# A change to a kernel

A Trainium2 kernel in Tile for eight cores. Each change is traced through the code before it is run; then its result is given, and at the end why.

## The inputs

From the reference program:

~~~python
kernel_name = 'mk_recurrent_d2_jaxref_r8_4f5700'
~~~

The reference program's inputs, by name, type and shape, before any split over the cores:

~~~text
L0_attn_x: bfloat16 [16, 256, 128]
L0_attn_Wq: bfloat16 [128, 512]
L0_attn_Wk: bfloat16 [128, 512]
L0_attn_Wv: bfloat16 [128, 128]
L0_attn_Wg: bfloat16 [128, 128]
L0_attn_Wgk1: bfloat16 [128, 16]
L0_attn_Wgk2: bfloat16 [16, 512]
L0_attn_bgk2: bfloat16 [512]
L0_attn_Wo: bfloat16 [128, 128]
L0_attn_gnw: bfloat16 [32]
L0_ffn_Wg: bfloat16 [8, 128]
L0_ffn_W1: bfloat16 [8, 512, 128]
L0_ffn_b1: bfloat16 [8, 512]
L0_ffn_Wo: bfloat16 [128, 256]
L0_ffn_bo: bfloat16 [128]
L1_attn_w_qkv: bfloat16 [128, 384]
L1_attn_w_proj: bfloat16 [128, 128]
L1_ffn_router_w: bfloat16 [16, 128]
L1_ffn_router_bias: bfloat16 [16]
L1_ffn_bank_mag: bfloat16 [16, 128, 256]
L1_ffn_bank_freq: bfloat16 [16, 128, 256]
L1_ffn_bank_phase: bfloat16 [16, 256]
L1_ffn_bank_down: bfloat16 [16, 256, 128]
L1_ffn_norm_w: bfloat16 [128]
~~~

## The kernel

This version passes the check below. Parts that the changes do not touch are left out, as marked.

~~~python
from concourse import mybir
import concourse.bass as bass
from concourse.libnrt import PhysicalAddress, get_dma_mask_from_physical, logical_to_physical_core_id
F32 = mybir.dt.float32
BF = mybir.dt.bfloat16
U32 = mybir.dt.uint32
ACT = mybir.ActivationFunctionType
ALU = mybir.AluOpType
AX = mybir.AxisListType
def input_shard_spec():
    return {"L0_attn_x": (("core_a", "core_b", "hbm"), None, None)}
def bc(ap, axis, n):
    u = ap.unsqueeze(axis)
    shp = list(u.shape)
    shp[axis] = n
    return u.to_broadcast(shp)
def route(logical, node):
    rank = logical % 8
    me, root = (logical_to_physical_core_id(lg, node) for lg in (logical, logical - rank))
    return rank, root, get_dma_mask_from_physical(me, root)
def kernel(tc, ins, outs):
    nc = tc.nc
    out = outs[0]
    V, S, G, T = nc.vector, nc.scalar, nc.gpsimd, nc.tensor
    mm = T.matmul
    PI2 = 6.283185307179586
    MAGIC = 12582912.0
    F16 = mybir.dt.float16
    ENG = mybir.EngineType
    with (
        tc.sbuf_pool(name="const", bufs=1) as cp,
        tc.sbuf_pool(name="work", bufs=1) as wp,
        tc.sbuf_pool(name="roll", bufs=3) as rp,
        tc.psum_pool(name="ps", bufs=3) as pp,
        tc.psum_pool(name="pf", bufs=3) as pf,
        tc.psum_pool(name="pl", bufs=2) as pl,
    ):
        def ps(shape, dt=F32, name="ps"):
            return pp.tile(shape, dt, name=name, tag="A")
        def psf(shape, dt=F32, name="psf"):
            return pf.tile(shape, dt, name=name, tag="F")
        def psl(shape, dt=F32, name="psl"):
            return pl.tile(shape, dt, name=name, tag="L")
        x_sb = cp.tile([128, 4, 128], BF, name="x_sb")
        nc.sync.dma_start(out=x_sb[:], in_=ins["L0_attn_x"][:, :, :].rearrange("b (t p) d -> p (b t) d", p=128))
        wgk1 = cp.tile([128, 16], BF, name="wgk1")
        nc.scalar.dma_start(out=wgk1[:], in_=ins["L0_attn_Wgk1"][:, :])
        wgk2 = cp.tile([17, 512], BF, name="wgk2")
        nc.scalar.dma_start(out=wgk2[0:16, :], in_=ins["L0_attn_Wgk2"][:, :])
        nc.scalar.dma_start(out=wgk2[16:17, :], in_=ins["L0_attn_bgk2"][:].unsqueeze(0))
        gw = cp.tile([8, 128], BF, name="gw")
        nc.sync.dma_start(out=gw[:], in_=ins["L0_ffn_Wg"][:, :])
        w1t = wp.tile([128, 1, 4096], BF, name="w1t", tag="t8d")
        nc.sync.dma_start_transpose(out=w1t[:], in_=ins["L0_ffn_W1"][:, :, :].rearrange("e h d -> (e h) d"))
        stack = cp.tile([89, 128], BF, name="stack")
# ... lines 56 to 59 left out
        nc.sync.dma_start(
            out=stack[56:57, :].rearrange("o (r q) -> o r q", r=4),
            in_=bc(ins["L0_attn_gnw"][:].unsqueeze(0), 1, 4),
        )
        w1a = wp.tile([128, 8, 256], BF, name="w1a", tag="ev0")
        b1t = wp.tile([128, 8, 256], BF, name="b1t", tag="ev1")
        wq = cp.tile([128, 512], BF, name="wq")
        nc.scalar.dma_start(out=wq[:], in_=ins["L0_attn_Wq"][:, :])
        wk = cp.tile([128, 512], BF, name="wk")
        nc.scalar.dma_start(out=wk[:], in_=ins["L0_attn_Wk"][:, :])
        wvg = cp.tile([128, 256], BF, name="wvg")
        nc.sync.dma_start(out=wvg[:, 0:128], in_=ins["L0_attn_Wv"][:, :])
        nc.sync.dma_start(out=wvg[:, 128:256], in_=ins["L0_attn_Wg"][:, :])
        wot = cp.tile([128, 2, 128], BF, name="wot")
        nc.sync.dma_start_transpose(out=wot[:], in_=ins["L0_ffn_Wo"][:, :])
        wo_a = cp.tile([128, 128], BF, name="wo_a")
        nc.sync.dma_start(out=wo_a[:], in_=ins["L0_attn_Wo"][:, :])
        nc.sync.dma_start(out=b1t[:], in_=ins["L0_ffn_b1"][:, 0:256].partition_broadcast(128))
        bo_bc = cp.tile([128, 128], BF, name="bo_bc")
        nc.sync.dma_start(out=bo_bc[:], in_=ins["L0_ffn_bo"][:].partition_broadcast(128))
        wqkv = cp.tile([128, 384], BF, name="wqkv")
        nc.sync.dma_start(out=wqkv[:], in_=ins["L1_attn_w_qkv"][:, :])
        wpr = cp.tile([128, 128], BF, name="wpr")
        nc.sync.dma_start(out=wpr[:], in_=ins["L1_attn_w_proj"][:, :])
        rb_bc = cp.tile([128, 16], BF, name="rb_bc")
        nc.sync.dma_start(out=rb_bc[:], in_=ins["L1_ffn_router_bias"][:].partition_broadcast(128))
        nw_bc = cp.tile([128, 128], BF, name="nw_bc")
        nc.sync.dma_start(out=nw_bc[:], in_=ins["L1_ffn_norm_w"][:].partition_broadcast(128))
        S.preload_act_table_set("softplus")
        idf = cp.tile([128, 128], F32, name="idf")
        G.memset(idf[:], 0.0)
        G.affine_select(out=idf[:], in_=idf[:], pattern=[[-1, 128]], compare_op=ALU.not_equal, fill=1.0, base=0, channel_multiplier=1)
        idb = cp.tile([128, 128], BF, name="idb")
        G.tensor_copy(idb[:], idf[:])
        mhalf = cp.tile([128, 16], F32, name="mhalf")
        G.memset(mhalf[:], -0.5)
        spread = cp.tile([128, 128], BF, name="spread")
        G.memset(spread[:], 1.0 / 16384)
        cen = cp.tile([128, 128], BF, name="cen")
        V.tensor_scalar(out=cen[:], in0=idf[:], scalar1=-1.0 / 128, scalar2=None, op0=ALU.add)
        wm = cp.tile([128, 512], BF, name="wm")
        zer = rp.tile([128, 512], BF, name="zer", tag="cs")
        G.memset(zer[:], 0.0)
        V.memset(wm[:], 1.0)
        lrT = wp.tile([17, 512], BF, name="lrT")
        G.memset(lrT[:], 1.0)
        def rsqrt_dve(x, yi, a):
            V.tensor_scalar(out=yi[:], in0=x[:].bitcast(mybir.dt.int32), scalar1=1, scalar2=None, op0=ALU.logical_shift_right)
            V.tensor_scalar(out=yi[:], in0=yi[:], scalar1=-1.0, scalar2=float(0x5F3759DF), op0=ALU.mult, op1=ALU.add)
            yf = yi[:].bitcast(F32)
            for _ in range(2):
                V.tensor_tensor(a[:], yf, yf, ALU.mult)
                V.scalar_tensor_tensor(out=a[:], in0=a[:], scalar=0.5, in1=x[:], op0=ALU.mult, op1=ALU.mult)
                V.scalar_tensor_tensor(out=yf, in0=a[:], scalar=1.5, in1=yf, op0=ALU.subtract, op1=ALU.mult)
            return yf
        def rsqrt_pool(dst, src, n, mul, add):
            G.tensor_scalar(out=dst, in0=src, scalar1=mul, scalar2=add, op0=ALU.mult, op1=ALU.add)
            G.tensor_tensor(dst, dst, mhalf[:, 0:n], ALU.pow)
        def layernorm(src, dst, tiles, name, mid=None):
            n = len(tiles)
            st = wp.tile([128, n, 6], F32, name=name + "st")
            mv = wp.tile([128, n, 2], F32, name=name + "mv")
            rs = wp.tile([128, n], F32, name=name + "rs")
# ... lines 123 to 131 left out
        def top2(sc, nt, n, io, name, mask=None):
            v8 = wp.tile([128, nt, 8], F32, name=name + "v8")
            i8 = wp.tile([128, nt, 8], U32, name=name + "i8")
            for t in range(nt):
                V.max(out=v8[:, t, :], in_=sc[:, t, :])
            for t in range(nt):
                V.max_index(out=i8[:, t, :], in_max=v8[:, t, :], in_values=sc[:, t, :])
            m = wp.tile([128, nt, n], F32, name=name + "m")
            o1 = wp.tile([128, nt, n], F32, name=name + "o1")
            iob = bc(io[:], 1, nt)
            V.tensor_tensor(o1[:], iob, i8[:, :, 0:1].to_broadcast([128, nt, n]), ALU.is_equal)
            V.tensor_tensor(m[:], iob, i8[:, :, 1:2].to_broadcast([128, nt, n]), ALU.is_equal)
            V.tensor_tensor(m[:] if mask is None else mask, m[:], o1[:], ALU.add)
            return v8, m, o1
        ms = tc.manual_schedule(engines={ENG.PE, ENG.SP})
        same = all(route(lg, 0) == route(lg, 1) for lg in range(128))
        arms = 128 if same else 256
        def warm(n, w=512, pool=ps):
            junk = pool([128, 512], F32, "junk")
            for _ in range(n):
                mm(junk[:, 0:w], lhsT=wm[:, 0:128], rhs=wm[:, 0:w], start=True, stop=True)
        ms.__enter__()
        xn = wp.tile([128, 4, 128], BF, name="xn")
# ... lines 155 to 159 left out
        xnT = wp.tile([128, 512], BF, name="xnT")
        V.tensor_copy(xnT[:], xtp[:])
        cc = cp.tile([128, 128], BF, name="cc")
        G.memset(cc[:, 0:64], 1.0 / 16)
        G.memset(cc[:, 64:128], -1.0 / 16)
        G.affine_select(out=cc[:, 0:64], in_=cc[:, 0:64], pattern=[[-1, 64]], compare_op=ALU.is_gt, fill=0.0, base=0, channel_multiplier=1)
        G.affine_select(out=cc[:, 0:64], in_=cc[:, 0:64], pattern=[[0, 64]], compare_op=ALU.is_ge, fill=0.0, base=63, channel_multiplier=-1)
        G.affine_select(out=cc[:, 64:128], in_=cc[:, 64:128], pattern=[[1, 64]], compare_op=ALU.is_ge, fill=0.0, base=64, channel_multiplier=-1)
        G.affine_select(out=cc[:, 64:128], in_=cc[:, 64:128], pattern=[[0, 64]], compare_op=ALU.is_gt, fill=0.0, base=-63, channel_multiplier=1)
        cd = cp.tile([128, 2], BF, name="cd")
        G.memset(cd[:], -1.0 / 16)
        G.affine_select(out=cd[:, 0:1], in_=cd[:, 0:1], pattern=[[0, 1]], compare_op=ALU.is_gt, fill=0.0, base=-63, channel_multiplier=1)
        G.affine_select(out=cd[:, 1:2], in_=cd[:, 1:2], pattern=[[0, 1]], compare_op=ALU.is_ge, fill=0.0, base=63, channel_multiplier=-1)
        io8 = cp.tile([128, 8], F32, name="io8")
        G.iota(io8[:], pattern=[[1, 8]], base=0, channel_multiplier=0, allow_small_or_imprecise_dtypes=True)
        tri = cp.tile([128, 128], BF, name="tri")
        G.memset(tri[:], 1.0)
        G.affine_select(out=tri[:], in_=tri[:], pattern=[[1, 128]], compare_op=ALU.is_ge, fill=0.0, base=0, channel_multiplier=-1)
        utr = cp.tile([128, 128], BF, name="utr")
        G.memset(utr[:], 1.0)
        G.affine_select(out=utr[:], in_=utr[:], pattern=[[1, 128]], compare_op=ALU.is_gt, fill=0.0, base=0, channel_multiplier=-1)
        onesb = cp.tile([128, 128], BF, name="onesb")
        G.memset(onesb[:], 1.0)
        hm = cp.tile([128, 16], F32, name="hm")
        G.memset(hm[:], 1.0)
        G.affine_select(out=hm[:], in_=hm[:], pattern=[[-8, 16]], compare_op=ALU.is_ge, fill=0.0, base=0, channel_multiplier=1)
        G.affine_select(out=hm[:], in_=hm[:], pattern=[[8, 16]], compare_op=ALU.is_gt, fill=0.0, base=8, channel_multiplier=-1)
        hmb = cp.tile([128, 16], BF, name="hmb")
        G.tensor_copy(hmb[:], hm[:])
        io16 = cp.tile([128, 16], F32, name="io16")
        G.iota(io16[:], pattern=[[1, 16]], base=0, channel_multiplier=0, allow_small_or_imprecise_dtypes=True)
        iop = cp.tile([128, 1], F32, name="iop")
        G.iota(iop[:], pattern=[[0, 1]], base=1, channel_multiplier=1, allow_small_or_imprecise_dtypes=True)
        ior = cp.tile([128, 128, 16], BF, name="ior")
        G.iota(ior[:], pattern=[[1, 128], [0, 16]], base=1, channel_multiplier=0, allow_small_or_imprecise_dtypes=True)
        va = wp.tile([128, 4, 16, 9], BF, name="va")
        G.memset(va[:], 1.0)
        warm(2)
        lrp = ps([16, 512], F32, "lrp")
        mm(lrp[:], lhsT=wgk1[:], rhs=xnT[:], start=True, stop=True)
        S.activation(lrT[0:16, :], lrp[:], ACT.Copy)
        gtp = psf([128, 8], BF, "gtp")
        T.transpose(gtp[:], gw[:], idb[0:8, 0:8])
        gateT = cp.tile([128, 8], BF, name="gateT")
# ... lines 204 to 208 left out
        sp = wp.tile([128, 4, 512], BF, name="sp")
# ... lines 210 to 213 left out
        gl = wp.tile([128, 4, 8], F32, name="gl")
# ... lines 215 to 218 left out
        zs = wp.tile([128, 4], F32, name="zs")
        V.tensor_reduce(out=zs[:], in_=gl[:], axis=AX.X, op=ALU.add)
        V.tensor_tensor(gm[:], gm[:], gl[:], ALU.mult)
        s2 = wp.tile([128, 4], F32, name="s2")
        V.tensor_reduce(out=s2[:], in_=gm[:], axis=AX.X, op=ALU.add)
        den = wp.tile([128, 4], F32, name="den")
        V.scalar_tensor_tensor(out=den[:], in0=zs[:], scalar=1e-9, in1=s2[:], op0=ALU.mult, op1=ALU.add)
        V.reciprocal(den[:], den[:])
        csum = wp.tile([128, 4], F32, name="csum")
        V.tensor_tensor(csum[:], s2[:], den[:], ALU.mult)
        comb = wp.tile([128, 4, 8], F32, name="comb")
        V.scalar_tensor_tensor(out=comb[:], in0=gm[:], scalar=0.5, in1=bc(den[:], 2, 8), op0=ALU.mult, op1=ALU.mult)
        stT = cp.tile([128, 89], F32, name="stT")
        ph = cp.tile([128, 32], F32, name="ph")
        wo_s = cp.tile([128, 128], BF, name="wo_s")
        b1h = cp.tile([128, 32], F32, name="b1h")
        def small_weights():
            stp = ps([128, 89], BF, "stp")
            T.transpose(stp[:], stack[:], idb[0:89, 0:89])
            V.tensor_copy(stT[:], stp[:])
            V.tensor_scalar(out=ph[:], in0=stT[:, 24:56], scalar1=0.1 + PI2 / 4, scalar2=1.0 / PI2, op0=ALU.add, op1=ALU.mult)
            V.tensor_scalar(out=wo_s[:], in0=wo_a[:], scalar1=stT[:, 56:57], scalar2=0.5, op0=ALU.mult, op1=ALU.mult)
            V.tensor_scalar(out=b1h[:], in0=stT[:, 57:89], scalar1=0.5, scalar2=None, op0=ALU.mult)
        xnT1 = wp.tile([128, 512], BF, name="xnT1")
        V.tensor_scalar(out=xnT1[:], in0=xnT[:], scalar1=1.0, scalar2=None, op0=ALU.add)
        def fold(k):
            wv = w1t[:, 0, :].rearrange("p (e j) -> p e j", e=8)[:, 2 * k : 2 * k + 2, 0:256]
            wbp = psf([128, 2, 256], F32, "wbp")
            mm(wbp[:], lhsT=cen[:], rhs=wv, start=True, stop=False)
            mm(wbp[:], lhsT=spread[:], rhs=b1t[:, 2 * k : 2 * k + 2, :], start=False, stop=True)
            S.activation(w1a[:, 2 * k : 2 * k + 2, :], wbp[:], ACT.Copy)
        cb = wp.tile([128, 4, 8, 128], BF, name="cb", tag="t8c")
        def combine_rows():
            cbp = ps([32, 128], F32, "cbp")
            T.transpose(cbp[:], comb[:].rearrange("p t e -> p (t e)"), idf[:])
            cbt = wp.tile([32, 128], BF, name="cbt")
            V.tensor_copy(cbt[:], cbp[:])
            cdr = nc.dram_tensor("comb_scratch", [32, 128], BF, kind="Internal")
            nc.sync.dma_start(out=cdr[:, :], in_=cbt[:])
            for t in range(4):
                nc.sync.dma_start(out=cb[:, t, :, :], in_=cdr[t * 8 : t * 8 + 8, :].partition_broadcast(128))
        dcp = ps([128, 8], F32, "dcp")
        for s in range(2):
            for h in range(4):
                o = dcp[:, s * 4 + h : s * 4 + h + 1]
                mm(o, lhsT=sp[:, 2 * s, h * 128 : (h + 1) * 128], rhs=cd[:, 0:1], start=True, stop=False)
                mm(o, lhsT=sp[:, 2 * s + 1, h * 128 : (h + 1) * 128], rhs=cd[:, 1:2], start=False, stop=True)
        dec = wp.tile([128, 8], F32, name="dec")
        S.activation(dec[:], dcp[:], ACT.Exp)
        gla_ = wp.tile([128, 4, 4, 512], BF, name="gla", tag="pt16")
        ep, em, qi, ki = (gla_[:, i] for i in range(4))
        ko = wp.tile([128, 4, 256], BF, name="ko")
        v_sb = wp.tile([128, 4, 128], BF, name="v_sb")
        sg = wp.tile([128, 4, 128], BF, name="sg")
        on = wp.tile([128, 4, 128], BF, name="on")
        oT = wp.tile([128, 512], BF, name="oT")
        s0 = wp.tile([128, 4, 128], F32, name="s0", tag="f2b")
        aT = {k: wp.tile([128, 8, 128], BF, name="aT" + k) for k in ("00", "01", "11")}
        def gla(s):
            cs = slice(s * 256, s * 256 + 256)
            ts = slice(2 * s, 2 * s + 2)
            for h in range(4):
                gq = ps([128, 2, 256], F32, "gq")
                for u in range(2):
                    mm(gq[:, 0, u * 128 : (u + 1) * 128], lhsT=sp[:, 2 * s + u, h * 128 : (h + 1) * 128], rhs=cc[:], start=True, stop=True)
                mm(gq[:, 1, :], lhsT=wq[:, h * 128 : (h + 1) * 128], rhs=xnT[:, cs], start=True, stop=True)
                S.activation(ep[:, h, cs], gq[:, 0, :], ACT.Exp)
# ... lines 286 to 289 left out
                V.tensor_tensor(ki[:, h, cs], kp[:], em[:, h, cs], ALU.mult)
                V.tensor_scalar(out=ko[:, h, s * 128 : (s + 1) * 128], in0=ki[:, h, s * 256 : s * 256 + 128], scalar1=dec[:, s * 4 + h : s * 4 + h + 1], scalar2=None, op0=ALU.mult)
                yield
            vgp = psf([128, 2, 256], F32, "vgp")
            for u in range(2):
                t = 2 * s + u
                mm(vgp[:, u, :], lhsT=xnT[:, t * 128 : (t + 1) * 128], rhs=wvg[:], start=True, stop=True)
            S.activation(v_sb[:, ts, :], vgp[:, :, 0:128], ACT.Copy)
            S.activation(sg[:, ts, :], vgp[:, :, 128:256], ACT.Tanh, scale=0.5)
            V.scalar_tensor_tensor(out=sg[:, ts, :], in0=sg[:, ts, :], scalar=1.0, in1=vgp[:, :, 128:256], op0=ALU.add, op1=ALU.mult)
            op = psl([128, 2, 128], F32, "op")
            yield
            b0 = slice(s * 256, s * 256 + 128)
            b1 = slice(s * 256 + 128, s * 256 + 256)
            for kind in ("00", "11", "01"):
                ap_ = ps([128, 4, 128], F32, "ap" + kind)
# ... lines 306 to 309 left out
                if kind == "00":
                    V.tensor_tensor(dst, ap_[:], bc(tri[:], 1, 4), ALU.mult)
                    continue
                S.activation(dst, ap_[:], ACT.Copy)
                if kind == "11":
                    G.affine_select(out=dst, in_=dst, pattern=[[0, 4], [1, 128]], compare_op=ALU.is_ge, fill=0.0, base=0, channel_multiplier=-1)
            yield
            for h in range(4):
                i = s * 4 + h
                hc = slice(h * 32, (h + 1) * 32)
                mm(op[:, 0, hc], lhsT=aT["00"][:, i, :], rhs=v_sb[:, 2 * s, hc], start=True, stop=True)
                mm(op[:, 1, hc], lhsT=aT["01"][:, i, :], rhs=v_sb[:, 2 * s, hc], start=True, stop=False)
                mm(op[:, 1, hc], lhsT=aT["11"][:, i, :], rhs=v_sb[:, 2 * s + 1, hc], start=False, stop=True)
            op8 = op[:].rearrange("p t (h v) -> p (t h) v", v=32)
            osq = rp.tile([128, 8, 32], F32, name="osq", tag="fs", bufs=2)
            S.activation(osq[:], op8, ACT.Square)
            oss = rp.tile([128, 8], F32, name="oss", bufs=2)
            V.tensor_reduce(out=oss[:], in_=osq[:], axis=AX.X, op=ALU.add)
            ors = rp.tile([128, 8], F32, name="ors", bufs=2)
            V.tensor_scalar(out=oss[:], in0=oss[:], scalar1=1.0 / 32, scalar2=1e-5 * 128.0, op0=ALU.mult, op1=ALU.add)
            oyi = rp.tile([128, 8], mybir.dt.int32, name="oyi", bufs=2)
            ors = rsqrt_dve(oss, oyi, ors)
            V.tensor_tensor(on[:, ts, :].rearrange("p t (h v) -> p (t h) v", v=32), op8, bc(ors, 2, 32), ALU.mult)
            V.tensor_tensor(on[:, ts, :], on[:, ts, :], sg[:, ts, :], ALU.mult)
            yield
            otp = psf([128, 256], BF, "otp")
            for u in range(2):
                T.transpose(otp[:, u * 128 : (u + 1) * 128], on[:, 2 * s + u, :], idb[:])
            S.activation(oT[:, cs], otp[:], ACT.Copy)
            yield
            s0p = psf([128, 2, 128], F32, "s0p")
            for u in range(2):
                mm(s0p[:, u, :], lhsT=oT[:, cs][:, u * 128 : (u + 1) * 128], rhs=wo_s[:], start=True, stop=True)
            S.activation(s0[:, ts, :], s0p[:], ACT.Copy)
            yield
        f0l = {}
        def ffn(s):
            cs = slice(s * 256, s * 256 + 256)
            f0l[s] = psl([128, 2, 128], F32, "f0p")
            ths, ggs = {}, {}
            def gate_half(e):
                bp = psf([128, 2, 256], F32, "bp")
                ths[e] = rp.tile([128, 2, 256], BF, name="th", tag="tm", bufs=8)
                for c in range(2):
                    i = e * 4 + 2 + c
                    mm(bp[:, c, :], lhsT=w1t[:, 0, i * 128 : (i + 1) * 128], rhs=xnT[:, cs], start=True, stop=True)
                for c in range(2):
                    i = e * 4 + 2 + c
                    S.activation(ths[e][:, c, :], bp[:, c, :], ACT.Tanh, scale=0.5, bias=b1h[:, i : i + 1])
            xcs = {}
            def scaled(e):
                xcs[e] = rp.tile([128, 2, 128], BF, name="xc")
                G.tensor_tensor(xcs[e][:], xnT1[:, cs].rearrange("p (t n) -> p t n", t=2), cb[:, 2 * s : 2 * s + 2, e, :], ALU.mult)
            def linear_half(e):
                xc = xcs.pop(e)
                ap_ = ps([128, 2, 256], F32, "ap")
                for c in range(2):
                    mm(ap_[:, c, :], lhsT=w1a[:, e, c * 128 : (c + 1) * 128], rhs=xc[:].rearrange("p t n -> p (t n)"), start=True, stop=True)
                ggs[e] = rp.tile([128, 2, 256], BF, name="gg")
                V.scalar_tensor_tensor(out=ggs[e][:], in0=ths.pop(e)[:], scalar=1.0, in1=ap_[:], op0=ALU.add, op1=ALU.mult)
            def down0(e):
                gg = ggs.pop(e)
                for c in range(2):
                    for u in range(2):
                        mm(f0l[s][:, u, :], lhsT=gg[:, c, u * 128 : (u + 1) * 128], rhs=wot[:, c, :], start=(e == 0 and c == 0 and u == 0), stop=(e == 7 and c == 1), skip_group_check=True)
            for e in range(10):
                if e < 8:
                    scaled(e)
                    gate_half(e)
                if 1 <= e < 9:
                    linear_half(e - 1)
                if e >= 2:
                    down0(e - 2)
                yield
        x1 = wp.tile([128, 4, 128], F32, name="x1")
        x1p = wp.tile([128, 4, 128], F32, name="x1p")
        xdr = nc.dram_tensor("x1_scratch", [512, 128], F32, kind="Internal")
        rdr = nc.dram_tensor("rank_scratch", [16, 512], BF, kind="Internal")
        xm = wp.tile([128, 4, 128], F32, name="xm")
        xmb = wp.tile([128, 4, 128], BF, name="xmb")
        xmT = wp.tile([128, 512], BF, name="xmT")
        qT2 = wp.tile([128, 512], BF, name="qT2")
        kT2 = wp.tile([128, 512], BF, name="kT2")
        rmb = wp.tile([128, 4, 16], BF, name="rmb")
        rk = wp.tile([128, 4, 16], BF, name="rk")
        rkf = wp.tile([128, 4, 16], F32, name="rkf")
        wtb = wp.tile([128, 4, 16], BF, name="wtb")
        rT = wp.tile([16, 512], BF, name="rT")
        rbc = wp.tile([128, 16, 512], BF, name="rbc", tag="t16")
        P = wp.tile([128, 4, 128, 16], BF, name="P")
        pT = wp.tile([128, 16, 512], BF, name="pT", tag="pt16")
        def kmv(h):
            V.tensor_scalar(out=km[:, h, 256:512], in0=kT2[:, 256:512], scalar1=hm[:, h : h + 1], scalar2=None, op0=ALU.mult)
        top = {}
        def l1a(s):
            cs = slice(s * 256, s * 256 + 256)
            ts = slice(2 * s, 2 * s + 2)
            f0p = f0l[s]
            f0 = rp.tile([128, 2, 128], F32, name="f0", tag="fs", bufs=2)
            t0 = rp.tile([128, 2, 128], F32, name="t0", tag="yv", bufs=2)
            for u in range(2):
                V.scalar_tensor_tensor(out=f0[:, u, :], in0=bo_bc[:], scalar=csum[:, 2 * s + u : 2 * s + u + 1], in1=f0p[:, u, :], op0=ALU.mult, op1=ALU.add)
            yield
            S.activation(t0[:], f0[:], ACT.Tanh, scale=0.5)
            yield
            V.tensor_tensor(f0[:], f0[:], s0[:, ts, :], ALU.mult)
            V.scalar_tensor_tensor(out=t0[:], in0=t0[:], scalar=1.0, in1=f0[:], op0=ALU.add, op1=ALU.mult)
            V.scalar_tensor_tensor(out=x1[:, ts, :], in0=t0[:], scalar=0.5, in1=x_sb[:, ts, :], op0=ALU.mult, op1=ALU.add)
            st = wp.tile([128, 2, 6], F32, name=f"ln1st{s}")
            mv = wp.tile([128, 2, 2], F32, name=f"ln1mv{s}")
            rs = wp.tile([128, 2], F32, name=f"ln1rs{s}")
# ... lines 421 to 433 left out
                T.transpose(xmp[:, u * 128 : (u + 1) * 128], xm[:, 2 * s + u, :], idf[:])
            yield
            xmT32 = rp.tile([128, 256], F32, name="xmT32", tag="yv", bufs=2)
            V.tensor_copy(xmT32[:], xmp[:])
            S.activation(xmT[:, cs], xmp[:], ACT.Copy)
            yield
            rlp = ps([128, 2, 16], F32, "rlp")
            for u in range(2):
                mm(rlp[:, u, :], lhsT=xmT32[:, u * 128 : (u + 1) * 128], rhs=stT[:, 8:24], start=True, stop=True)
            qkp = ps([128, 2, 256], F32, "qkp")
            mm(qkp[:, 1, :], lhsT=wqkv[:, 128:256], rhs=xmT[:, cs], start=True, stop=True)
            mm(qkp[:, 0, :], lhsT=wqkv[:, 0:128], rhs=xmT[:, cs], start=True, stop=True)
            yield
            G.tensor_copy(xmb[:, ts, :], xm[:, ts, :])
            S.activation(kT2[:, cs], qkp[:, 1, :], ACT.Copy)
            S.activation(qT2[:, cs], qkp[:, 0, :], ACT.Copy)
            vp = ps([128, 2, 128], F32, "vp")
            for u in range(2):
                mm(vp[:, u, :], lhsT=xmT[:, cs][:, u * 128 : (u + 1) * 128], rhs=wqkv[:, 256:384], start=True, stop=True)
            S.activation(va[:, ts, :, 0:8], vp[:].rearrange("p t (h d) -> p t h d", d=8), ACT.Copy)
            for h in range(4 if s else 0, 10 if s else 16):
                nc.sync.dma_start(out=km[8 * h : 8 * h + 8, h, cs], in_=kT2[8 * h : 8 * h + 8, cs])
            rl = rp.tile([128, 2, 16], F32, name="rl", bufs=2)
            V.tensor_tensor(rl[:], rlp[:], bc(rb_bc[:], 1, 2), ALU.add)
            rv8, _, ro1 = top2(rl, 2, 16, io16, f"r{s}", rmb[:, ts, :])
            top[s] = (rv8, ro1)
            yield
            rkp = ps([128, 2, 16], F32, "rkp")
            for u in range(2):
                t = 2 * s + u
                for t2 in range(t):
                    mm(rkp[:, u, :], lhsT=onesb[:], rhs=rmb[:, t2, :], start=(t2 == 0), stop=False)
                mm(rkp[:, u, :], lhsT=utr[:], rhs=rmb[:, t, :], start=(t == 0), stop=True)
            yield
            V.scalar_tensor_tensor(out=rk[:, ts, :], in0=rkp[:], scalar=1.0, in1=rmb[:, ts, :], op0=ALU.add, op1=ALU.mult)
            V.scalar_tensor_tensor(out=rkf[:, ts, :], in0=rkp[:], scalar=1.0, in1=rmb[:, ts, :], op0=ALU.add, op1=ALU.mult)
            yield
            rtp = ps([16, 256], BF, "rtp")
            for u in range(2):
                T.transpose(rtp[:, u * 128 : (u + 1) * 128], rk[:, 2 * s + u, :], idb[:])
            yield
            S.activation(rT[:, cs], rtp[:], ACT.Copy)
            nc.sync.dma_start(out=rdr[:, cs], in_=rT[:, cs])
            for h in range(10 if s else 16, 16):
                nc.sync.dma_start(out=km[8 * h : 8 * h + 8, h, cs], in_=kT2[8 * h : 8 * h + 8, cs])
            for qd in range(2):
                nc.sync.dma_start(out=rbc[:, qd * 8 : qd * 8 + 8, cs], in_=rdr[qd * 8 : qd * 8 + 8, cs].partition_broadcast(128))
            yield
            nc.sync.dma_start(out=xdr[cs, :].rearrange("(t p) d -> p t d", p=128), in_=x1[:, ts, :])
            nc.sync.dma_start(out=x1p[64 * s : 64 * s + 64, :, :], in_=xdr[cs, :].rearrange("(p t) d -> p t d", t=4))
        def weights():
            rr = wp.tile([128, 4], F32, name="rr")
            rw1 = wp.tile([128, 4], F32, name="rw1")
            for s in range(2):
                rv8 = top[s][0]
                V.tensor_tensor(rr[:, 2 * s : 2 * s + 2], rv8[:, :, 1], rv8[:, :, 0], ALU.subtract)
            yield
            S.activation(rr[:], rr[:], ACT.Exp)
            yield
            V.tensor_scalar(out=rw1[:], in0=rr[:], scalar1=1.0, scalar2=None, op0=ALU.add)
            V.reciprocal(rw1[:], rw1[:])
            V.tensor_tensor(rr[:], rr[:], rw1[:], ALU.mult)
            V.tensor_tensor(rw1[:], rw1[:], rr[:], ALU.subtract)
            for s in range(2):
                V.tensor_tensor(top[s][1][:], top[s][1][:], bc(rw1[:, 2 * s : 2 * s + 2], 2, 16), ALU.mult)
                V.tensor_tensor(wtb[:, 2 * s : 2 * s + 2, :], rmb[:, 2 * s : 2 * s + 2, :], bc(rr[:, 2 * s : 2 * s + 2], 2, 16), ALU.mult)
            for s in range(2):
                V.tensor_tensor(wtb[:, 2 * s : 2 * s + 2, :], wtb[:, 2 * s : 2 * s + 2, :], top[s][1][:], ALU.add)
            yield
        def onehot(t, h=None):
            r = slice(0, 128) if h is None else slice(64 * h, 64 * h + 64)
            V.tensor_tensor(P[:, t, r, :], ior[:, r, :], bc(rk[:, t, :], 1, 128 if h is None else 64), ALU.is_equal)
        def slots(s, q):
            cs = slice(s * 256, s * 256 + 256)
            V.tensor_scalar(out=pT[:, q * 8 : q * 8 + 8, cs], in0=rbc[:, q * 8 : q * 8 + 8, cs], scalar1=iop[:], scalar2=None, op0=ALU.is_equal)
        y = wp.tile([128, 4, 128], BF, name="y")
        done = []
        def attention(lag):
            oaps, pts = {}, {}
            def av(i):
                s, h = divmod(i, 16)
                if h == 0:
                    oaps[s] = psl([128, 2, 16, 9], F32, "oap")
                oap = oaps[s]
                pt = pts.pop(i)
                mm(oap[:, 0, h, :], lhsT=pt[:, 0:128], rhs=va[:, 2 * s, h, :], start=True, stop=True)
                mm(oap[:, 1, h, :], lhsT=pt[:, 128:256], rhs=va[:, 2 * s, h, :], start=True, stop=False)
                mm(oap[:, 1, h, :], lhsT=pt[:, 256:384], rhs=va[:, 2 * s + 1, h, :], start=False, stop=True)
                if h == 15:
                    rc = rp.tile([128, 2, 16], F32, name="rc", bufs=1)
                    V.reciprocal(rc[:], oap[:, :, :, 8])
                    V.tensor_tensor(y[:, 2 * s : 2 * s + 2, :].rearrange("p b (h d) -> p b h d", d=8), oap[:, :, :, 0:8], bc(rc[:], 3, 8), ALU.mult)
            for i in range(32):
                done.append(i)
                s, h = divmod(i, 16)
                c0 = s * 256
                scp = psf([128, 384], F32, "scp")
                mm(scp[:, 0:256], lhsT=km[:, h, c0 : c0 + 128], rhs=qT2[:, c0 : c0 + 256], start=True, stop=True)
                mm(scp[:, 256:384], lhsT=km[:, h, c0 + 128 : c0 + 256], rhs=qT2[:, c0 + 128 : c0 + 256], start=True, stop=True)
                pt = rp.tile([128, 384], BF, name="pt", bufs=6)
                S.activation(pt[:], scp[:], ACT.Exp, scale=8.0 ** -0.5)
                dgv = pt[:].rearrange("p (b f) -> p b f", b=3)[:, 0:3:2, :]
                G.affine_select(out=dgv, in_=dgv, pattern=[[0, 2], [1, 128]], compare_op=ALU.is_ge, fill=0.0, base=0, channel_multiplier=-1)
                pts[i] = pt
                if i >= lag:
                    av(i - lag)
                yield
            for i in range(32 - lag, 32):
                av(i)
            yield
        def run(g, n=100):
            for _ in range(n):
                if next(g, 0) == 0:
                    return
        xgoe = wp.tile([128, 2, 16, 128], BF, name="xgoe", tag="t8d")
        xg, oe = xgoe[:, 0], xgoe[:, 1]
        xps = {}
        def xgpart(q, t, pool=ps):
            if t == 0:
                xps[q] = pool([128, 512], F32, "xp")
            mm(xps[q][:], lhsT=xmb[:, t, :], rhs=P[:, t, q * 32 : q * 32 + 32, :].rearrange("p r e -> p (r e)"), start=(t == 0), stop=(t == 3))
            if t == 3:
                V.tensor_copy(xg[:, :, q * 32 : q * 32 + 32].rearrange("p e r -> p r e"), xps.pop(q)[:].rearrange("p (r e) -> p r e", e=16))
        def xgather(q):
            for t in range(4):
                xgpart(q, t)
        g0, g1, u0, u1 = gla(0), gla(1), ffn(0), ffn(1)
        run(g0, 2)
        combine_rows()
        km = wp.tile([128, 16, 512], BF, name="km", tag="km")
        bmag = cp.tile([128, 16, 256], BF, name="bmag")
        bfrq = cp.tile([128, 16, 256], BF, name="bfrq")
        bdn = cp.tile([128, 16, 2, 128], BF, name="bdn")
        for hf in range(2):
            e = slice(hf * 8, hf * 8 + 8)
            nc.sync.dma_start(out=bfrq[:, e, :], in_=ins["L1_ffn_bank_freq"][e, :, :].rearrange("n d h -> d n h"))
        for hf in range(2):
            e = slice(hf * 8, hf * 8 + 8)
            nc.sync.dma_start(out=bmag[:, e, :], in_=ins["L1_ffn_bank_mag"][e, :, :].rearrange("n d h -> d n h"))
        for hf in range(2):
            e = slice(hf * 8, hf * 8 + 8)
            nc.sync.dma_start(out=bdn[:, e, :, :], in_=ins["L1_ffn_bank_down"][e, :, :].rearrange("n (c p) d -> p n c d", p=128))
        for q in range(4):
            nc.sync.dma_start(out=km[:, 4 * q : 4 * q + 4, :], in_=bc(zer[:], 1, 4))
        run(g0, 2)
        small_weights()
        fold(0)
        run(g0, 1)
        run(g1, 1)
        run(g0, 1)
        fold(1)
        run(g1, 1)
        fold(2)
        run(g0, 1)
        run(g1, 1)
        fold(3)
        run(g1, 1)
        run(u0, 1)
# ... lines 592 to 598 left out
        ws = wp.tile([128, 16], F32, name="ws")
        def slotw(wsp):
            for t in range(4):
                for e in range(16):
                    mm(wsp[:, e : e + 1], lhsT=P[:, t, :, e], rhs=wtb[:, t, e : e + 1], start=(t == 0 and e == 0), stop=(t == 3), skip_group_check=True)
                    if e % 4 == 3:
                        yield
        def attw(u, n):
            for _ in range(n):
                warm(1, 384)
                run(u, 1)
        def ffnw(u, n):
            for _ in range(n):
                run(u, 1)
        ffnw(u0, 3)
        ffnw(u1, 1)
        run(u0)
        def step(*gens):
            for g in gens:
                run(g, 1)
        l0, l1 = l1a(0), l1a(1)
        att = attention(4)
        step(l0, l0, l0, l0, l0)
        ffnw(u1, 2)
        run(g1, 1)
        ffnw(u1, 2)
        run(g1)
        ffnw(u1, 3)
        step(l0, l0, u1, l0, l0)
        run(u1)
        warm(2)
        step(l0, l0)
        warm(2)
        step(l0, l0)
        ms2 = tc.manual_schedule(engines={ENG.DVE, ENG.Activation, ENG.Pool})
        ms2.__enter__()
        def heads(u, n, w=128):
            for _ in range(n):
                run(u, 1)
                if w:
                    warm(1, w)
        step(l1, l1, l1, l1)
        onehot(0)
        heads(att, 4)
        heads(att, 2, 0)
        step(l1)
        onehot(1, 0)
        step(l1)
        heads(att, 1, 0)
        xgpart(3, 0, psl)
        step(l1)
        onehot(1, 1)
        step(l1, l1)
        xgpart(0, 0)
        heads(att, 2, 0)
        xgpart(3, 1)
        heads(att, 1, 0)
        kmv(0)
        kmv(1)
        step(l1)
        xgpart(0, 1)
        heads(att, 1, 0)
        step(l1, l1)
        w = weights()
        step(w)
        xgpart(1, 0)
        onehot(2)
        kmv(2)
        kmv(3)
        onehot(3)
        step(l1)
        heads(att, 2, 0)
        xgpart(1, 1)
        step(w)
        heads(att, 1, 0)
        step(w)
        for q in (3, 0):
            xgpart(q, 2)
            heads(att, 1, 0)
        for q in (3, 0):
            xgpart(q, 3)
            heads(att, 1, 0)
        slots(0, 0)
# ... lines 682 to 699 left out
        sqk = rp.tile([128, 2, 512], BF, name="sqk", tag="fs", bufs=2)
        def squares():
            for j, z in enumerate((qT2, kT2)):
                G.tensor_tensor(sqk[:, j, :], z[:], z[:], ALU.mult)
        flag = wp.tile([1, 1], mybir.dt.int32, name="flag")
        def makeflag():
# ... lines 706 to 712 left out
            nmx = wp.tile([128, 1], F32, name="nmx")
            vio = wp.tile([128, 2], BF, name="vio")
            V.tensor_reduce(out=nmx[:], in_=nqp[:, 0:8, :].rearrange("p a b -> p (a b)"), axis=AX.X, op=ALU.max)
            V.tensor_scalar(out=vio[0:16, 1:2], in0=nqp[0:16, 8, 0:1], scalar1=128.5, scalar2=None, op0=ALU.is_gt)
            V.tensor_scalar(out=vio[:, 0:1], in0=nmx[:], scalar1=160.0, scalar2=None, op0=ALU.is_gt)
            yield
            flp = ps([1, 1], F32, "flp")
# ... lines 720 to 724 left out
        def slow():
            sc = 8.0 ** -0.5
            for s in range(2):
                for b in range(2):
                    t = 2 * s + b
                    n = 128 * (b + 1)
                    c0 = s * 256
                    yp = psf([128, 16, 8], F32, "yp")
                    zr = rp.tile([128, 16], F32, name="zr", bufs=1)
                    for h in range(16):
                        kmh = rp.tile([128, 256], BF, name="kmh", tag="pt", bufs=6)
                        V.tensor_scalar(out=kmh[:, 0:n], in0=kT2[:, c0 : c0 + n], scalar1=hm[:, h : h + 1], scalar2=None, op0=ALU.mult)
                        qs = ps([128, 256], F32, "qs")
                        mm(qs[:, 0:n], lhsT=qT2[:, t * 128 : (t + 1) * 128], rhs=kmh[:, 0:n], start=True, stop=True)
                        sm = rp.tile([128, 512], F32, name="sm", tag="fs", bufs=2)[:, 0:n]
                        V.tensor_copy(sm, qs[:, 0:n])
                        G.affine_select(out=sm[:, n - 128 : n], in_=sm[:, n - 128 : n], pattern=[[-1, 128]], compare_op=ALU.is_ge, fill=-3.0e38, base=0, channel_multiplier=1)
                        mx = rp.tile([128, 1], F32, name="mx", bufs=2)
                        V.tensor_reduce(out=mx[:], in_=sm, axis=AX.X, op=ALU.max)
                        V.tensor_scalar(out=sm, in0=sm, scalar1=mx[:], scalar2=-1.0e6, op0=ALU.subtract, op1=ALU.max)
                        pq = rp.tile([128, 256], BF, name="pq", bufs=2)
                        S.activation(pq[:, 0:n], sm, ACT.Exp, scale=sc, accum_out=zr[:, h : h + 1])
                        for b2 in range(b + 1):
                            ptp = ps([128, 128], BF, "ptp")
                            T.transpose(ptp[:], pq[:, b2 * 128 : (b2 + 1) * 128], idb[:])
                            ptt = rp.tile([128, 128], BF, name="ptt", bufs=2)
                            V.tensor_copy(ptt[:], ptp[:])
                            mm(yp[:, h, :], lhsT=ptt[:], rhs=va[:, 2 * s + b2, h, 0:8], start=(b2 == 0), stop=(b2 == b))
                    V.reciprocal(zr[:], zr[:])
                    V.tensor_tensor(y[:, t, :].rearrange("p (h d) -> p h d", d=8), yp[:], bc(zr[:], 2, 8), ALU.mult)
            run(proj())
            for r in range(1, 4):
                V.tensor_scalar(out=rk[:], in0=rkf[:], scalar1=-128.0 * r, scalar2=0.0, op0=ALU.add, op1=ALU.max)
                for t in range(4):
                    onehot(t)
# ... lines 760 to 771 left out
                for g in range(8):
                    mag(g)
                    magt(g)
                    cs = rp.tile([128, 512], BF, name="cs", tag="cs")
# ... lines 776 to 778 left out
        r_sb = wp.tile([128, 4096], F32, name="r_sb", tag="km")
        hid = wp.tile([128, 16, 2, 128], BF, name="hid", tag="t8c")
        f1p = psl([128, 4, 128], F32, "f1p")
        def experts(g, w, ap):
            for e2 in range(2):
                e = g * 2 + e2
                for c in range(2):
                    mm(ap[:, (e2 * 2 + c) * 128 : (e2 * 2 + c + 1) * 128], lhsT=w[:, e, c * 128 : (c + 1) * 128], rhs=xg[:, e, :], start=True, stop=True)
        def rsl(g):
            return r_sb[:, g * 512 : g * 512 + 256].bitcast(F16)
        yvs, krs = {}, {}
        def fsoft(g):
            fp_ = ps([128, 512], F32, "fp")
            experts(g, bfrq, fp_)
            S.activation(r_sb[:, g * 512 : (g + 1) * 512], fp_[:], ACT.Softplus)
        def turns(g, on_act=False):
            fs = r_sb[:, g * 512 : (g + 1) * 512]
            yvs[g] = rp.tile([128, 4, 128], F16, name="yv", tag="yh")
            if on_act:
                for n in range(4):
                    S.activation(yvs[g][:, n, :], fs[:, n * 128 : (n + 1) * 128], ACT.Identity, scale=1.0 / PI2, bias=ph[:, g * 4 + n : g * 4 + n + 1])
                return
            V.scalar_tensor_tensor(out=yvs[g][:], in0=fs.rearrange("p (n f) -> p n f", n=4), scalar=1.0 / PI2, in1=bc(ph[:, g * 4 : g * 4 + 4], 2, 128), op0=ALU.mult, op1=ALU.add)
        def nearest(g):
            krs[g] = rp.tile([128, 4, 128], F16, name="kr", bufs=2)
            V.tensor_scalar(out=krs[g][:], in0=yvs[g][:], scalar1=MAGIC, scalar2=MAGIC, op0=ALU.add, op1=ALU.subtract)
        def residue(g, eng):
            eng.tensor_tensor(rsl(g).rearrange("p (n f) -> p n f", n=4), yvs.pop(g)[:], krs.pop(g)[:], ALU.subtract)
        def fpart(g):
            fsoft(g)
            turns(g)
            nearest(g)
            residue(g, V)
        tms, mps = {}, {}
        def mag(g):
            mps[g] = psf([128, 512], F32, "mp")
            experts(g, bmag, mps[g])
        def magt(g):
            tms[g] = rp.tile([128, 512], BF, name="tm", tag="tm", bufs=8)
            S.activation(tms[g][:], mps.pop(g)[:], ACT.Tanh)
        def sin(g, cs):
            S.activation(cs[:], rsl(g), ACT.Sin, scale=6.2831845)
        def hidden(g, cs):
            hidden1(g, cs)
            hidden2(g)
        def hidden1(g, cs, eng=V):
            hv = hid[:, g * 2 : g * 2 + 2, :, :]
            eng.tensor_tensor(hv.rearrange("p n c f -> p (n c f)"), tms[g][:], cs[:], ALU.mult)
        dps = {}
        def downs(g):
            dps[g] = ps([128, 2, 128], F32, "dp")
            for e2 in range(2):
                e = g * 2 + e2
                for c in range(2):
                    mm(dps[g][:, e2, :], lhsT=hid[:, e, c, :], rhs=bdn[:, e, c, :], start=(c == 0), stop=(c == 1))
        def weigh(g, on_act=False):
            dp = dps.pop(g)
            if on_act:
                for e2 in range(2):
                    e = g * 2 + e2
                    S.activation(oe[:, e, :], dp[:, e2, :], ACT.Copy, scale=ws[:, e : e + 1])
            else:
                V.tensor_tensor(oe[:, g * 2 : g * 2 + 2, :], dp[:], bc(ws[:, g * 2 : g * 2 + 2], 2, 128), ALU.mult)
        def hidden2(g):
            downs(g)
            weigh(g)
        def combine(g, first):
            for e2 in range(2):
                e = g * 2 + e2
                for t in range(4):
                    mm(f1p[:, t, :], lhsT=pT[:, e, t : 512 : 4], rhs=oe[:, e, :], start=(first and e == 0 and t == 0), stop=(e == 15), skip_group_check=True)
        s1p = psl([128, 4, 128], F32, "s1p")
        def proj():
            ytp = ps([128, 512], BF, "ytp")
            for t in range(4):
                T.transpose(ytp[:, t * 128 : (t + 1) * 128], y[:, t, :], idb[:])
            yT = rp.tile([128, 512], BF, name="yT", bufs=1)
            S.activation(yT[:], ytp[:], ACT.Copy)
            yield
            for t in range(4):
                mm(s1p[:, t, :], lhsT=yT[:, t : 512 : 4], rhs=wpr[:], start=True, stop=True)
            yield
# ... lines 861 to 877 left out
        def near(g, eng):
            nearest(g)
            residue(g, eng)
# ... lines 881 to 902 left out
        for g in range(10):
            if 1 <= g < 9:
                downs(g - 1)
            if g < 8:
# ... lines 907 to 909 left out
                cv[g] = rp.tile([128, 512], BF, name="cs", tag="cs")
# ... lines 911 to 921 left out
        run(pj, 1)
        ms2.__exit__(None, None, None)
        ms.__exit__(None, None, None)
        ev = [wp.tile([128, 8, 256], BF, name=f"ev{hf}", tag=f"ev{hf}") for hf in range(2)]
        for hf in range(2):
            nc.sync.dma_start(out=ev[hf][:], in_=bmag[:, 8 * hf : 8 * hf + 8, :])
        fv = nc.values_load(flag[0:1, 0:1], min_val=0, max_val=64)
        fss = wp.tile([128, 4], F32, name="fss")
        fsq = wp.tile([128, 4, 128], BF, name="fsq")
        f1 = wp.tile([128, 4, 128], F32, name="f1", tag="f2b")
        sl = wp.tile([128, 4, 128], F32, name="sl")
        xo = wp.tile([128, 2, 2, 128], BF, name="xo")
        def tail():
            for t in range(4):
                S.activation(fsq[:, t, :], f1p[:, t, :], ACT.Square, accum_out=fss[:, t : t + 1])
            for hf in range(2):
                ts = slice(2 * hf, 2 * hf + 2)
                rsqrt_pool(fss[:, ts], fss[:, ts], 2, 1.0 / 128, 1e-6)
            for hf in range(2):
                ts = slice(2 * hf, 2 * hf + 2)
                V.tensor_tensor(f1[:, ts, :], f1p[:, ts, :], bc(nw_bc[:], 1, 2), ALU.mult)
            for hf in range(2):
                ts = slice(2 * hf, 2 * hf + 2)
                for t in (2 * hf, 2 * hf + 1):
                    S.activation(sl[:, t, :], f1[:, t, :], ACT.Silu, scale=fss[:, t : t + 1])
                V.tensor_tensor(sl[:, ts, :], sl[:, ts, :], s1p[:, ts, :], ALU.mult)
                V.tensor_tensor(xo[:, hf, :, :], sl[:, ts, :], x1p[:, ts, :], ALU.add)
        with tc.If(fv > 0, preferred_fallthrough_block=False) as cmp:
            slow()
# ... lines 951 to 974 left out
~~~

## The check

Each version is built for the chip and then run in the instruction-level simulator with its race detector on. The run must end, and the outputs must be finite and agree with the reference within bounds. A version can fail by a data race, a semaphore race, a deadlock, NaN or inf, wrong values, a read of memory that it has not written, or a refusal by the build. The simulator fills memory that was never written with NaN and refuses most reads of bytes that still belong to an earlier tile. Tile gives a tile its slot at its first write; tiles of one tag take their slots in the order in which the code first writes them, while other ready work may be reordered; a deadlock over slots is found when the kernel is built.

## Change 1, to the kernel above

~~~diff
--- before.py
+++ after.py
@@ -98,8 +98,6 @@
         cen = cp.tile([128, 128], BF, name="cen")
         V.tensor_scalar(out=cen[:], in0=idf[:], scalar1=-1.0 / 128, scalar2=None, op0=ALU.add)
         wm = cp.tile([128, 512], BF, name="wm")
-        zer = rp.tile([128, 512], BF, name="zer", tag="cs")
-        G.memset(zer[:], 0.0)
         V.memset(wm[:], 1.0)
         lrT = wp.tile([17, 512], BF, name="lrT")
         G.memset(lrT[:], 1.0)
@@ -186,6 +184,11 @@
         G.affine_select(out=hm[:], in_=hm[:], pattern=[[8, 16]], compare_op=ALU.is_gt, fill=0.0, base=8, channel_multiplier=-1)
         hmb = cp.tile([128, 16], BF, name="hmb")
         G.tensor_copy(hmb[:], hm[:])
+        hm4 = cp.tile([128, 4], F32, name="hm4")
+        V.tensor_reduce(out=hm4[:], in_=hm[:].rearrange("p (a i) -> p i a", i=4), axis=AX.X, op=ALU.add)
+        qm = wp.tile([128, 4, 512], BF, name="qm")
+        for a in range(4):
+            G.memset(qm[:, a, :], 0.0)
         io16 = cp.tile([128, 16], F32, name="io16")
         G.iota(io16[:], pattern=[[1, 16]], base=0, channel_multiplier=0, allow_small_or_imprecise_dtypes=True)
         iop = cp.tile([128, 1], F32, name="iop")
@@ -390,6 +393,7 @@
         xmT = wp.tile([128, 512], BF, name="xmT")
         qT2 = wp.tile([128, 512], BF, name="qT2")
         kT2 = wp.tile([128, 512], BF, name="kT2")
+        km = wp.tile([128, 4, 512], BF, name="km")
         rmb = wp.tile([128, 4, 16], BF, name="rmb")
         rk = wp.tile([128, 4, 16], BF, name="rk")
         rkf = wp.tile([128, 4, 16], F32, name="rkf")
@@ -398,8 +402,9 @@
         rbc = wp.tile([128, 16, 512], BF, name="rbc", tag="t16")
         P = wp.tile([128, 4, 128, 16], BF, name="P")
         pT = wp.tile([128, 16, 512], BF, name="pT", tag="pt16")
-        def kmv(h):
-            V.tensor_scalar(out=km[:, h, 256:512], in0=kT2[:, 256:512], scalar1=hm[:, h : h + 1], scalar2=None, op0=ALU.mult)
+        def kmv(s, i):
+            cs = slice(s * 256, s * 256 + 256)
+            V.tensor_scalar(out=km[:, i, cs], in0=kT2[:, cs], scalar1=hm4[:, i : i + 1], scalar2=None, op0=ALU.mult)
         top = {}
         def l1a(s):
             cs = slice(s * 256, s * 256 + 256)
@@ -445,14 +450,18 @@
             mm(qkp[:, 0, :], lhsT=wqkv[:, 0:128], rhs=xmT[:, cs], start=True, stop=True)
             yield
             G.tensor_copy(xmb[:, ts, :], xm[:, ts, :])
+            S.activation(qT2[:, cs], qkp[:, 0, :], ACT.Copy)
             S.activation(kT2[:, cs], qkp[:, 1, :], ACT.Copy)
-            S.activation(qT2[:, cs], qkp[:, 0, :], ACT.Copy)
             vp = ps([128, 2, 128], F32, "vp")
             for u in range(2):
                 mm(vp[:, u, :], lhsT=xmT[:, cs][:, u * 128 : (u + 1) * 128], rhs=wqkv[:, 256:384], start=True, stop=True)
             S.activation(va[:, ts, :, 0:8], vp[:].rearrange("p t (h d) -> p t h d", d=8), ACT.Copy)
-            for h in range(4 if s else 0, 10 if s else 16):
-                nc.sync.dma_start(out=km[8 * h : 8 * h + 8, h, cs], in_=kT2[8 * h : 8 * h + 8, cs])
+            for a in range(1 - s, 4):
+                nc.sync.dma_start(out=qm[32 * a : 32 * a + 32, a, cs], in_=qT2[32 * a : 32 * a + 32, cs])
+            if s == 0:
+                V.tensor_copy(qm[0:32, 0, cs], qT2[0:32, cs])
+                for i in range(4):
+                    kmv(0, i)
             rl = rp.tile([128, 2, 16], F32, name="rl", bufs=2)
             V.tensor_tensor(rl[:], rlp[:], bc(rb_bc[:], 1, 2), ALU.add)
             rv8, _, ro1 = top2(rl, 2, 16, io16, f"r{s}", rmb[:, ts, :])
@@ -474,8 +483,6 @@
             yield
             S.activation(rT[:, cs], rtp[:], ACT.Copy)
             nc.sync.dma_start(out=rdr[:, cs], in_=rT[:, cs])
-            for h in range(10 if s else 16, 16):
-                nc.sync.dma_start(out=km[8 * h : 8 * h + 8, h, cs], in_=kT2[8 * h : 8 * h + 8, cs])
             for qd in range(2):
                 nc.sync.dma_start(out=rbc[:, qd * 8 : qd * 8 + 8, cs], in_=rdr[qd * 8 : qd * 8 + 8, cs].partition_broadcast(128))
             yield
@@ -528,8 +535,9 @@
                 s, h = divmod(i, 16)
                 c0 = s * 256
                 scp = psf([128, 384], F32, "scp")
-                mm(scp[:, 0:256], lhsT=km[:, h, c0 : c0 + 128], rhs=qT2[:, c0 : c0 + 256], start=True, stop=True)
-                mm(scp[:, 256:384], lhsT=km[:, h, c0 + 128 : c0 + 256], rhs=qT2[:, c0 + 128 : c0 + 256], start=True, stop=True)
+                a, i4 = divmod(h, 4)
+                mm(scp[:, 0:256], lhsT=km[:, i4, c0 : c0 + 128], rhs=qm[:, a, c0 : c0 + 256], start=True, stop=True)
+                mm(scp[:, 256:384], lhsT=km[:, i4, c0 + 128 : c0 + 256], rhs=qm[:, a, c0 + 128 : c0 + 256], start=True, stop=True)
                 pt = rp.tile([128, 384], BF, name="pt", bufs=6)
                 S.activation(pt[:], scp[:], ACT.Exp, scale=8.0 ** -0.5)
                 dgv = pt[:].rearrange("p (b f) -> p b f", b=3)[:, 0:3:2, :]
@@ -560,7 +568,6 @@
         g0, g1, u0, u1 = gla(0), gla(1), ffn(0), ffn(1)
         run(g0, 2)
         combine_rows()
-        km = wp.tile([128, 16, 512], BF, name="km", tag="km")
         bmag = cp.tile([128, 16, 256], BF, name="bmag")
         bfrq = cp.tile([128, 16, 256], BF, name="bfrq")
         bdn = cp.tile([128, 16, 2, 128], BF, name="bdn")
@@ -573,8 +580,6 @@
         for hf in range(2):
             e = slice(hf * 8, hf * 8 + 8)
             nc.sync.dma_start(out=bdn[:, e, :, :], in_=ins["L1_ffn_bank_down"][e, :, :].rearrange("n (c p) d -> p n c d", p=128))
-        for q in range(4):
-            nc.sync.dma_start(out=km[:, 4 * q : 4 * q + 4, :], in_=bc(zer[:], 1, 4))
         run(g0, 2)
         small_weights()
         fold(0)
@@ -653,8 +658,8 @@
         heads(att, 2, 0)
         xgpart(3, 1)
         heads(att, 1, 0)
-        kmv(0)
-        kmv(1)
+        kmv(1, 0)
+        kmv(1, 1)
         step(l1)
         xgpart(0, 1)
         heads(att, 1, 0)
@@ -663,8 +668,8 @@
         step(w)
         xgpart(1, 0)
         onehot(2)
-        kmv(2)
-        kmv(3)
+        kmv(1, 2)
+        kmv(1, 3)
         onehot(3)
         step(l1)
         heads(att, 2, 0)
~~~

### Trace

1. The diff, hunk by hunk.
   - `zer` (roll, tag "cs") and its memset go.
   - `hm4` [128,4] F32 (const) and `qm` [128,4,512] BF (work) are added, with one V reduce and four G memsets.
   - `km` becomes [128,4,512] BF, made earlier and without `tag="km"`.
   - `kmv(h)` becomes `kmv(s, i)`, scaling by `hm4`.
   - In `l1a`, the `qT2` and `kT2` copies swap; DMAs into `km` become DMAs into `qm`; s=0 adds a V copy and four `kmv(0, i)`.
   - The later `km` DMA loop goes.
   - The score matmuls take `km[:, i4]` and `qm[:, a]`.
   - The old `km` tile and its four zeroing DMAs go.
   - The four late `kmv` calls become `kmv(1, 0..3)`.

2. Does `hm4` hold the right mask? The two selects on `hm` keep p-8h >= 0 and 8+8h-p > 0, so `hm[p,h]` is 1 for 8h <= p < 8h+8. The view `"p (a i) -> p i a", i=4` has h = 4a+i, and the sum over a gives 1 where (p//8)%4 == i. Column 0 covers partitions 0-7, 32-39, 64-71 and 96-103. It is an F32 SBUF reduce along the free dimension, legal on VectorE, after the Pool selects. Correct.

3. Do the new score operands select one head? For h=0, a=0 and i4=0: `qm[:,0]` lives on 0-31 and `km[:,0]` on 0-7 within it, which is head 0. For h=6, a=1 and i4=2: 32-63 meets 48-55, head 6. For h=15, a=3 and i4=3: 96-127 meets 120-127. The products equal the old masked ones, and the 256 and 128 column ranges are unchanged.

4. Who writes each byte of `qm`? Pool zeroes all four planes over 512 columns. For s=0, `range(1, 4)` DMAs planes 1, 2, 3 on their 32 partitions, and `V.tensor_copy(qm[0:32, 0, cs], ...)` fills plane 0. For s=1, `range(0, 4)` covers all four in columns 256-511. Nothing is left unwritten or duplicated. The DMAs have one contiguous run of 512 bytes per partition and no dtype change, so the SP queue may carry them. Tile orders memset, partial write and matmul read by the accesses; every SBUF start is a multiple of 32. No gap here.

5. Is `km` written before the first read in code order? For s=0, `kmv(0, i)` runs for i=0..3 in the segment that writes `kT2`. `l0` gets 5+4+2+2 = 13 steps before the first `heads(att, 4)`. The visible yields give 11 segments, with the `kT2` one sixth, plus whatever lines 421 to 433 yield; those lines are left out. For s=1, `l1` has 4+1+1+1+2 = 9 steps before `kmv(1, 0)`. With three unseen yields `kT2` would be in segment 9, within the thirteen steps and the nine.

6. Do heads of s=1 come after all late `kmv` calls? Head counts run 4, 6, 7, 9, 10, then `kmv(1,0)` and `kmv(1,1)`, 11, then `kmv(1,2)` and `kmv(1,3)`, 13, 14, 16, 18. Head 16 is the first of s=1 and is issued after both pairs. Planes 0 and 3 are both ready in code order.

7. Can the engine orders lock? On ACT, `qT2` is copied, then `kT2`; both read the one `qkp`, whose two matmuls precede. SP then issues the `qm` DMAs, which wait for that copy and the memset. Neither depends on a later SP instruction. Under `ms2` the late `kmv` reads `kT2` and `hm4` only. Removing the SP zeroing removes waits, not signals: Tile makes its own. `zer` was merely an early occupant of "cs". No cycle follows.

8. Does `km` collide with `r_sb`? `km` by its name still falls under "km" with `r_sb`, 16384 bytes, one slot. `km` is first written in `l1a`, `r_sb` in `fsoft`, and release waits for the last matmul reading `km`. `slow` as printed builds `kmh` from `kT2`, not from `km`; its left-out lines are not judged.

9. Does SBUF still hold everything? The old `km` shared "km" with the 16 KiB `r_sb`, so shrinking it saves nothing. `zer` shared "cs" and saves nothing either. Growth is 4096 for `qm` plus 32 for `hm4`. In bytes per partition, padded to 32:
   - const: the three banks 24576, `ior` 4096, other printed tiles 12064; 40736.
   - work: "pt16", "t16", `P` and "km" 4 x 16384 = 65536; "t8d" and "t8c" 16384; ev0 and ev1 8192; `sp` 4096; `aT` 6144; `x1`, `x1p`, `xm`, `sl`, `ko`, f2b 12288; sixteen 1 KiB tiles (`lrT`, `xn`, `xnT`, `xnT1`, `v_sb`, `sg`, `on`, `oT`, `xmb`, `xmT`, `qT2`, `kT2`, `rT`, `y`, `fsq`, `xo`) 16384; `va` 1152; small ones 2592; 132768.
   - roll: cs 3072, fs 4096, tm 8192, xc 1536, gg 3072, yv 2048, pt 4608, yh 3072, kr 2048, yT 1024, pq and ptt 1536, small ones 704; 35008.

   The sum is 208512 before the change.

10. What is the limit? The Trainium skill's page on SBUF gives 224 KiB active less 16 KiB of descriptor scratch, about 208 KiB. The old printed sum leaves about 4480. The gate's `top2` (`gm`, with `io8` made for it) would take 4 x 128 = 512, and the layernorm that fills `xn` 96+32+32 = 160. Their calls are left out, yet `gm` and `xn` are used. That leaves about 3800, while 4128 is asked for: about 320 over. Without those calls the sum would be 212640, just inside. If the untagged `km` instead gets its own slot, 4096 more are needed, and the total is over even on printed tiles alone.

11. Can the sum be an overcount? Each listed tag has one slot per `bufs` at its largest tile: "fs" 2048 from `sqk`, "yv" 1024 from `t0`, "tm" eight of 1024. Shared tags were counted once. Padding adds a few hundred bytes, so the margin is thin, but unseen tiles in `makeflag` and elsewhere can only add.

12. Weighing. Values, write coverage, code order and queue order all close; the riskiest new access, the matmul read of `qm[:, a]`, is closed by the four memsets, the DMAs and the V copy. The open fault is space: 4 KiB of new buffer with no slot given back, landing a few hundred bytes over 208 KiB. The forecast is that the build finds no space, with the thin margin as the main doubt.

Verdict before the run: the build refuses it (chance of passing: 36 in 100).

### Result

The version was refused by the build.

~~~text
ValueError: Not enough space for pool "roll" with 34.1875 kb per partition, max_allocated=0 in MemoryType.SB. There was 33.71875 kb per partition left
Pool allocated at kernel.py:45
~~~

## Trying a fix

Steps 9 and 10 found this. The message's 34.1875 kb is step 9's 35008 bytes for "roll"; 33.71875 kb left means 480 bytes missing after `qm` and `hm4`. A repair must free them: `sl` (2048), first written in `tail`, can reuse the slot of `qm`, dead after attention.

~~~diff
--- before.py
+++ after.py
@@ -187,5 +187,5 @@
         hm4 = cp.tile([128, 4], F32, name="hm4")
         V.tensor_reduce(out=hm4[:], in_=hm[:].rearrange("p (a i) -> p i a", i=4), axis=AX.X, op=ALU.add)
-        qm = wp.tile([128, 4, 512], BF, name="qm")
+        qm = wp.tile([128, 4, 512], BF, name="qm", tag="qm")
         for a in range(4):
             G.memset(qm[:, a, :], 0.0)
@@ -935,5 +935,5 @@
         fsq = wp.tile([128, 4, 128], BF, name="fsq")
         f1 = wp.tile([128, 4, 128], F32, name="f1", tag="f2b")
-        sl = wp.tile([128, 4, 128], F32, name="sl")
+        sl = wp.tile([128, 4, 128], F32, name="sl", tag="qm")
         xo = wp.tile([128, 2, 2, 128], BF, name="xo")
         def tail():
~~~

`sl` stops taking its own 2048 bytes, so "roll" should fit with 1568 to spare. The new dependency, the first write of `sl` waiting for the last score matmul, points backwards in code order, as `f1` after `s0` under "f2b" already does. The remaining risk is a fault in the new masking or DMA order that the refusal hid, or a left-out use of `sl`; both look small. Chance of passing: 88 in 100.

The patched version passed the check.

The pass, in the simulator and not on a chip, confirms that the patched version fits and that `sl` may take the slot of `qm`. The patch cures the fault. It gives up only the freedom to write `sl` before the last score matmul, and none of the change. The explicit tag on `qm` was not tested alone. The exact spare bytes stay unmeasured. Another place is `fsq`, 1024 bytes, also first written in `tail`.

## Why change 1 failed

Every tag of a pool keeps `bufs` slots at the size of its largest tile, and the pools share one budget, so the pool that the message names need not be the one that grew. Here "roll" is as large as before, and the growth lies in const and work. Before the change, 3648 bytes were spare, which is what protected these lines.

On a chip. The build refuses this version, so no program exists and nothing reaches a chip.

The trace in hindsight. The forecast was right. Steps 9 and 10 decided it, and both hold: the new tiles cost 4128 bytes and no slot shrinks.

Step 10's "about 320 over" was an estimate that rested on left-out calls of `top2` and the first layernorm. The message gives 480, about 160 bytes more than that estimate. The result also settles the doubt over `km`: under step 10's limit of about 208 KiB, a slot of its own would have made the shortfall at least about 3,700 bytes on the printed tiles alone, so it shares with `r_sb`. The refused version never ran, so its own result does not test the steps on values, order and queues; the patched version keeps that code and passed the check.

To carry over. When a change shrinks one tile and adds another, check whether the shrunk tile alone was the largest under its tag. If a tile such as `r_sb` still sets the slot size, nothing is freed, and the new tile must fit in the spare bytes, or bytes must be freed elsewhere, for example by tiles whose lifetimes do not overlap sharing a slot.
